# A change to a kernel

A Trainium2 kernel in raw Bass. Each change is traced through the code before it is run; then its result is given, and at the end why.

## The inputs

The reference program's inputs, by name, type and shape:

~~~text
x: float32 [8, 256, 512]
ctx_2048: float32 [8, 256, 512]
mask_BxSx4224_bf0: bool [8, 256, 1056]
mask_1xSxS2_ff0: float32 [1, 256, 256]
L0_xattn_wq: float32 [512, 512]
L0_xattn_wk: float32 [512, 512]
L0_xattn_wv: float32 [512, 512]
L0_xattn_wo: float32 [512, 512]
L0_ffn_gate_w: float32 [2048, 512]
L0_ffn_gate_b: float32 [2048]
L0_ffn_val_w: float32 [2048, 512]
L0_ffn_val_b: float32 [2048]
L0_ffn_out_w: float32 [512, 2048]
L0_ffn_out_b: float32 [512]
L1_xattn_Wq: float32 [512, 2048]
L1_xattn_bq: float32 [2048]
L1_xattn_Wk: float32 [512, 512]
L1_xattn_bk: float32 [512]
L1_xattn_Wv: float32 [512, 512]
L1_xattn_bv: float32 [512]
L1_xattn_Wo: float32 [2048, 512]
L1_xattn_qn_w: float32 [128]
L1_xattn_kn_w: float32 [128]
L1_ffn_router_w: float32 [8, 512]
L1_ffn_gate_w: float32 [8, 512, 352]
L1_ffn_up_w: float32 [8, 512, 352]
L1_ffn_down_w: float32 [8, 352, 512]
L1_ffn_s_gate_w: float32 [512, 704]
L1_ffn_s_gate_b: float32 [704]
L1_ffn_s_up_w: float32 [512, 704]
L1_ffn_s_up_b: float32 [704]
L1_ffn_s_down_w: float32 [704, 512]
L1_ffn_s_down_b: float32 [512]
~~~

## The kernel

This version passes the check below. Parts that the changes do not touch are left out, as marked.

~~~python
import math
from contextlib import ExitStack
import concourse.bass as bass
from concourse import mybir
ALU = mybir.AluOpType
ACT = mybir.ActivationFunctionType
AX = mybir.AxisListType
F32 = mybir.dt.float32
F32R = mybir.dt.float32r
BF16 = mybir.dt.bfloat16
U32 = mybir.dt.uint32
P = 128
D = 512
KD = D // P
# ... lines 15 to 19 left out
def after(engine, semaphore, count):
    if count > 0:
        engine.wait_ge(semaphore, count)
# ... lines 23 to 68 left out
class Last:
    def __init__(self, mem, sems, T, E, I):
# ... lines 71 to 74 left out
        self.sdb = mem.take("r_sdb", [P, D])
# ... lines 76 to 90 left out
class Keep:
    def __init__(self, sb, T, W, CH):
# ... lines 93 to 96 left out
        self.identb, self.magic = sb("f_identb", [P, P], BF16), sb("f_magic", [P, 1])
# ... lines 98 to 102 left out
class KeysValues:
    def __init__(self, mem):
        self.wk, self.wv = mem.pair("kv_wk", [P, KD, D]), mem.pair("kv_wv", [P, KD, D])
        self.cT = [mem.pair(f"kv_cT{j}", [P, KD, P]) for j in range(3)]
        self.end = mem.offset
class Prepared:
    def __init__(self, sb, T, NR):
        self.ax, self.qx, self.sx, self.sg, self.sv, self.rg, self.rrest = (
            sb("f0_" + n, [P, T]) for n in ("ax", "qx", "sx", "sg", "sv", "rg", "rrest"))
        self.r6 = sb("f0_r6", [P, T, NR], BF16)
    def place(self, mem, H, XS):
        self.bv, self.xn = mem.take("f0_bv", [P, H]), mem.take("f0_xn", [P, XS, D])
        self.xq = [mem.take(f"f0_xq{j}", [P, D], BF16) for j in range(2)]
        self.bo = mem.take("f0_bo", [P, D])
        self.rT = [mem.take(f"f0_rT{j}", [P, P], BF16) for j in range(3)]
        self.end = mem.offset
def attention0(nc, banks, X, eps, ident, ones, low, mid, high, keep, kv, x_dram, ctx_dram, ctxT_dram, w_dram, B, S, ahead,
               wk1_dram, wv1_dram, f_dram, gb_dram):
    T = B * S // P
    QT = S // P
    KT = 2 * QT
    SCALE = float(D) ** -0.5
    NR = 6
# ... lines 126 to 129 left out
    with Phase(nc) as ctx:
        def sem(name):
            return ctx.semaphore("a0_" + name)
# ... lines 133 to 135 left out
        wo = low.pair("a0_wo", [P, KD, D])
        kT = low.pair("a0_kT", [P, KD, 2 * S])
        V = low.pair("a0_V", [P, KT, D])
        xn = low.take("a0_xn", [P, QT, D])
        wq, wk, wv = (high.pair("a0_" + n, [P, KD, D]) for n in ("wq", "wk", "wv"))
# ... lines 141 to 144 left out
        cTraw, craw = mid.take("a0_cTraw", [P, KD, S]), mid.take("a0_craw", [P, QT, D])
        wraw = [mid.take(f"a0_wraw{j}", [P, KD, D]) for j in range(2)]
# ... lines 147 to 153 left out
        grow = wraw[1][0:NR, :, :].rearrange("p k n -> p (k n)")
# ... lines 155 to 178 left out
        def _(sp):
# ... lines 180 to 184 left out
            for j in range(2):
                cols = slice(j * D // 2, (j + 1) * D // 2)
# ... lines 187 to 197 left out
            for i in range(B):
# ... lines 199 to 211 left out
                if i * PER == PIECES:
                    sp.wait_ge(s_abs, PIECES)
                    sp.dma_start(grow, gb_dram.partition_broadcast(NR)).then_inc(s_grow, 16)
                    sp.dma_start(wraw[0][:], wv1_dram).then_inc(s_wv1, 16)
        @block.gpsimd
        def _(pool):
# ... lines 218 to 225 left out
            def gate_rows():
# ... lines 227 to 230 left out
                pool.tensor_copy(gb6[0:NR, :], grow).then_inc(s_gpart, 1)
                pool.wait_ge(s_gpart, 2)
                pool.tensor_tensor(grow, grow, gb6[0:NR, :], ALU.subtract).then_inc(s_gpart, 1)
# ... lines 234 to 242 left out
            pool.tensor_copy(keep.identb[:], ident[:])
# ... lines 244 to 264 left out
        def _(act):
            def query_weights(b):
                act.wait_ge(s_wq[b // 2], 16)
                cols = slice(b * P, (b + 1) * P)
                act.activation(wq.hi[:, :, cols], wraw[0][:, :, cols], ACT.Copy).then_inc(s_wqhi, 1)
            def weights(j):
                act.wait_ge(s_w[j], 16)
                act.activation(W[j].hi[:], wraw[j % 2][:], ACT.Copy).then_inc(s_whi, 1)
            def transposed_x(i):
                for t in range(QT):
                    act.wait_ge(tr.mm, i * QT + t + 1)
                    act.activation(xT.hi[:, :, t * P:(t + 1) * P],
                                   bank[6 + t][:].rearrange("p (k s) -> p k s", k=KD), ACT.Copy).then_inc(tr.hi, 1)
            def context_keys(i):
                act.wait_ge(s_cT, i * 16 + 16)
                act.activation(kT.hi[:, :, 0:S], cTraw[:], ACT.Copy).then_inc(s_cThi, 1)
            def context_values(i):
                act.wait_ge(s_c, i * 16 + 16)
                act.activation(V.hi[:, 0:QT, :], craw[:], ACT.Copy).then_inc(s_chi, 1)
            def projected(i, f, dst, b0, scale):
                for m in range(2):
                    act.wait_ge(f.mm, i * 2 + m + 1)
                    act.activation(dst[:, 2 * m:2 * m + 2, :], bank[b0 + m][:].rearrange("p (k s) -> p k s", k=2),
                                   ACT.Copy, scale=scale).then_inc(f.hi, 1)
# ... lines 289 to 292 left out
            def values(i):
                for t in range(QT):
                    act.wait_ge(v.mm, i * QT + t + 1)
                    act.activation(V.hi[:, QT + t, :], bank[6 + t][:], ACT.Copy).then_inc(v.hi, 1)
# ... lines 297 to 302 left out
            def turn(i, more):
                if more:
                    transposed_x(i + 1)
                else:
                    act.wait_ge(v.mm, B * QT)
                    act.wait_ge(ahead.ctx_loaded, 16)
                    for t in range(2):
                        act.activation(kv.cT[t].hi[:], ahead.ctx[:, :, t * P:(t + 1) * P], ACT.Copy).then_inc(s_ckhi, 1)
# ... lines 311 to 318 left out
                for t in range(QT):
                    act.wait_ge(pt.mm, i * QT + t + 1)
                    act.activation(pT.hi[:, :, t * P:(t + 1) * P],
                                   bank[4 + t][:].rearrange("p (k s) -> p k s", k=KT), ACT.Copy).then_inc(pt.hi, 1)
# ... lines 323 to 326 left out
                for m in range(2):
# ... lines 328 to 330 left out
                    act.activation(oT.hi[:, 2 * m:2 * m + 2, :],
                                   bank[2 + m][:].rearrange("p (k s) -> p k s", k=2), ACT.Copy).then_inc(o.hi, 1)
# ... lines 333 to 353 left out
            act.activation(kv.wk.hi[:], ahead.raw[:], ACT.Copy).then_inc(s_kvhi, 1)
            act.wait_ge(s_wv1, 16)
            act.wait_ge(k.mm, 2 * B)
            act.activation(kv.wv.hi[:], wraw[0][:], ACT.Copy).then_inc(s_kvhi, 1)
# ... lines 358 to 559 left out
def keys_values_ternary(nc, banks, X, eps, ident, ahead, keep, kv, prep, stored, W, rstd, f_dram, bias_dram, ctxT_dram, bk_dram,
                        bv_dram, qn_dram, kn_dram, k_dram, v_dram, B, S, G):
    T = B * S // P
# ... lines 563 to 569 left out
    READY = 2
    with Phase(nc) as ctx:
        def sem(name):
            return ctx.semaphore("kv_" + name)
        mem = Region(nc, keep.base)
        kst, vst = mem.take("kv_kst", [P, 2, G, S]), mem.take("kv_vst", [P, 2, QT, D])
        kf = [mem.take(f"kv_kf{j}", [P, G, HD]) for j in range(2)]
        ksq = [mem.take(f"kv_ksq{j}", [P, G, HD]) for j in range(2)]
        bk = mem.take("kv_bk", [P, D])
# ... lines 579 to 586 left out
        bv = sb("bv", [P, D])
# ... lines 588 to 598 left out
        s_v, s_vf = sem("v_product"), sem("v_staged")
# ... lines 600 to 602 left out
        s_bias, s_xn, s_ax, s_qx, s_sx, s_sg, s_rg, s_rp, s_xr = (sem(n) for n in (
# ... lines 604 to 645 left out
        def _(pool):
            def context_lo(t):
                pool.wait_ge(s_chi, t + 1 - READY)
# ... lines 649 to 657 left out
            context_lo(READY)
# ... lines 659 to 664 left out
            for j in range(3):
                pool.memset(prep.rT[j][:], 0.0)
        @block.scalar
        def _(act):
            def context_hi(t):
                b = t // QT
                act.wait_ge(s_c[b % 2], (b // 2 + b % 2) * 16)
                if t >= 3:
                    act.wait_ge(s_v, t - 2)
                src = cTraw[b % 2][:, :, t % QT * P:(t % QT + 1) * P]
                act.activation(cT[t % 3].hi[:], src, ACT.Copy).then_inc(s_chi, 1)
# ... lines 676 to 682 left out
            def keys_out(t):
# ... lines 684 to 687 left out
                act.activation(kst[:, b % 2, :, t % QT * P:(t % QT + 1) * P],
                               ktb[t % 2][:].rearrange("p (g s) -> p g s", g=G), ACT.Copy, scale=wn[:]).then_inc(s_kev, 1)
# ... lines 690 to 694 left out
            def round_x(t):
                act.wait_ge(s_sx, 1)
                act.activation(prep.xn[:, t, :], prep.xn[:, t, :], ACT.Identity, bias=magic[:],
                               scale=prep.sx[:, t:t + 1]).then_inc(s_xr, 1)
            context_hi(READY)
# ... lines 700 to 723 left out
        def _(dve):
# ... lines 725 to 737 left out
            def values_out(t):
                b = t // QT
                dve.wait_ge(s_v, t + 1)
# ... lines 741 to 763 left out
            def scales():
                c = slice(0, PREP)
                r6, rrest = prep.r6, prep.rrest
# ... lines 767 to 775 left out
                dve.tensor_copy(r6[:, c, 0:2], prep.rg[:, c].unsqueeze(2).broadcast_to([P, PREP, 2])).then_inc(s_rp, 1)
                dve.tensor_copy(r6[:, c, 3], prep.rg[:, c]).then_inc(s_rp, 1)
                dve.wait_ge(s_rp, 2)
                dve.tensor_tensor(rrest[:, c], prep.rg[:, c], r6[:, c, 0], ALU.subtract).then_inc(s_rp, 1)
                dve.wait_ge(s_rp, 3)
                dve.tensor_copy(r6[:, c, 2:5:2], rrest[:, c].unsqueeze(2).broadcast_to([P, PREP, 2])).then_inc(s_rp, 1)
                dve.wait_ge(s_rp, 4)
                dve.tensor_tensor(r6[:, c, 5], rrest[:, c], r6[:, c, 4], ALU.subtract).then_inc(s_rp, 1)
            def quantised_x(t):
                dve.wait_ge(s_xr, t + 1)
                dve.tensor_scalar(prep.xq[t][:], prep.xn[:, t, :], ROUND, 127.0, ALU.subtract, ALU.min)
# ... lines 787 to 817 left out
        def _(pe):
            def keys(t):
                after(pe, s_clo, t + 1 - READY)
# ... lines 821 to 831 left out
            def values(t):
# ... lines 833 to 836 left out
                last.then_inc(s_v, 1)
# ... lines 838 to 849 left out
def ffn0_attention1(nc, banks, X, eps, ident, ones, limit, W, keep, prep, stored, rstd, x1T_dram, ahead, first, wq1,
                    wq_dram, wo_dram, mask_dram, bq_dram, k_dram, v_dram, last, last_drams, B, S, G):
    T = B * S // P
    H = W[0].shape[2]
    NH = H // 512
# ... lines 855 to 857 left out
    READY = 2
    XS = 2 * GT
    HALF = H // 2
    NR = 6
# ... lines 862 to 872 left out
    with Phase(nc) as ctx:
        def sem(name):
            return ctx.semaphore("f0_" + name)
# ... lines 876 to 878 left out
        bv, xn, xq, bo, rT = prep.bv, prep.xn, prep.xq, prep.bo, prep.rT
        ax, qx, sx, sg, sv, rg, r6, rrest = (prep.ax, prep.qx, prep.sx, prep.sg, prep.sv, prep.rg, prep.r6, prep.rrest)
        gamma, rgamma, gb6, mv, identb, magic = keep.gamma, keep.rgamma, keep.gb6, keep.mv, keep.identb, keep.magic
# ... lines 882 to 884 left out
        x1n = [mem.take(f"f0_x1n{j}", [P, D]) for j in range(2)]
        hq = mem.take("f0_hq", [P, H], BF16)
        sc = [over.take(f"a1_scores{j}", [P, CT, S]) for j in range(2)]
        over.offset += 4 * XS * D
        V = [first.V, over.pair("a1_V", [P, CT, HD])]
        over = Region(nc, keep.slab)
        q = [over.pair(f"a1_q{j}", [P, C]) for j in range(2)]
        sq = [over.take(f"a1_sq{j}", [P, C]) for j in range(2)]
        K = [first.K, over.pair("a1_K", [P, C])]
        assert over.offset <= keep.slab + 2 * KD * H
        over = Region(nc, prep.end)
        oT = over.pair("a1_oT", [P, HG, C])
        pT = [over.pair(f"a1_pT{b}", [P, QT, S]) for b in range(NB)]
        wo = over.pair("a1_wo", [P, HG, D])
        assert over.offset == mem.offset
        sb = lambda name, shape, dt=F32: mem.take("a1_" + name, shape, dt)
        bqg = [first.bqg, sb("bqg", [P, HG])]
        ssq = sb("ssq", [P, HG, CT])
        qhalf = sb("qhalf", [P, CT])
        rq = sb("rq", [P, HG, CT])
        nmax, den, rden = (sb(n, [P, 2, CT]) for n in ("nmax", "den", "rden"))
        assert mem.offset <= last.limit
        sb = lambda name, shape, dt=F32: mem.take("f0_" + name, shape, dt)
        gs = [sb(f"gs{j}", [P, 512]) for j in range(2)]
        xqT = [sb(f"xqT{j}", [P, KD, P], BF16) for j in range(3)]
        vv = [sb(f"vv{j}", [P, 512]) for j in range(2)]
        ahalf = sb("ahalf", [P, T, 2])
        ah, qh, sh, so = (sb(n, [P, T]) for n in ("ah", "qh", "sh", "so"))
        mhalf = sb("mhalf", [P, 1])
        stats1, mv1 = sb("stats1", [P, T, 6]), sb("mv1", [P, T, 2])
        ve1, rstd1, nmr1 = (sb(n, [P, T]) for n in ("ve1", "rstd1", "nmr1"))
        assert mem.offset <= limit
        wq = [first.wq, wq1]
        wraw, xT, mask, bq = ahead.raw, first.xT, first.mask, first.bq
        gb, vb, x1b, fob, xb = banks[0:2], banks[2:4], banks[5], banks[4:8:2], banks[7][:].bitcast(BF16)
        qb, scb, ptb, ob, ssb = banks[0:2], banks[2:4], banks[4:6], banks[6], banks[7]
        s_id = sem("constants")
        s_xn, s_ax, s_qx, s_sx, s_sg, s_rg, s_rp = (sem(n) for n in (
            "xn", "absmax_x", "step_x", "scale_x", "product_scales", "gate_rscale", "gate_rscale_parts"))
        s_xr, s_xq, s_xT, s_rT, s_xTc, s_bo = (sem(n) for n in (
            "x_rounded", "xq", "xqT_product", "rT_product", "xqT_copied", "out_bias_added"))
        s_g, s_gs, s_v, s_vv, s_h = (sem(n) for n in ("gate", "silu", "val", "val_biased", "h"))
        s_half, s_ah, s_qh, s_sh, s_so, s_hr, s_hq = (sem(n) for n in (
            "absmax_half", "absmax_h", "step_h", "scale_h", "out_scale", "h_rounded", "hq"))
        s_st1, s_mv1, s_ve1, s_rstd1, s_nmr1, s_x1n, s_x1T, s_x1hi, s_x1lo = (sem(n) for n in (
            "next_stats", "next_mean_var", "next_var_eps", "next_rstd", "next_shift", "next_xn", "next_xT", "next_xT_hi",
            "next_xT_lo"))
        s_x1st = [sem(f"next_xT{j}_stored") for j in range(2)]
        s_raw, s_fhi, s_flo = sem("next_loaded"), sem("next_w_hi"), sem("next_w_lo")
        s_chunk = [sem(f"next_chunk{c}_loaded") for c in range(2)]
        s_hT, s_fout, s_fadded = sem("hqT_transposed"), sem("out"), sem("added")
        s_const, s_bqg = sema("constants"), sema("group_bias")
        s_wload = ctx.queue_semaphore("a1_w_loaded")
        s_wqhi, s_wqlo, s_wohi, s_wolo = sema("wq_hi"), sema("wq_lo"), sema("wo_hi"), sema("wo_lo")
        s_kraw, s_vraw = (ctx.queue_semaphore(f"a1_{n}_loaded") for n in "KV")
        s_khi, s_klo, s_vhi, s_vlo = (sema(n) for n in ("k_hi", "k_lo", "v_hi", "v_lo"))
        s_xc = [ctx.queue_semaphore(f"a1_x{j}_loaded") for j in range(2)]
        fq, ft, fo = (Flow(ctx, nc, "a1_" + n) for n in ("q", "pT", "oT"))
        s_sq, s_ssq, s_ssqc, s_rq = sema("q_squared"), sema("q_sum"), sema("q_sum_copied"), sema("q_rstd")
        s_sc, s_masked, s_nmax, s_exp, s_rden, s_p = (sema(n) for n in (
            "scores", "masked", "nmax", "exp", "rden", "probs"))
        s_out, s_added = sema("out"), sema("added")
        s_lstats, s_lmv, s_lve, s_lhalf = sema("last_stats"), sema("last_mean_var"), sema("last_var_eps"), sema("halves")
        ctx.start()
        block = ctx.enter_context(nc.Block())
        @block.sync
        def _(sp):
            def chunk(c):
                for n, x in enumerate((xT[c].hi, xT[c].lo)):
                    sp.dma_start(f32(x[:]), x1T_dram[n][:, :, c * C:(c + 1) * C]).then_inc(s_chunk[c], 16)
            def hidden_transposed(t):
                sp.wait_ge(s_hq, t + 1)
# ... lines 957 to 962 stand in the diff
                sp.dma_start(x1T_dram[0][:, :, cols], f32(x1T[t % 2].hi[:])).then_inc(s_x1st[t % 2], 16)
                sp.dma_start(x1T_dram[1][:, :, cols], f32(x1T[t % 2].lo[:])).then_inc(s_x1st[t % 2], 16)
            def keys_values(n):
                g, c = n // NC, n % NC
                if n > 1:
                    sp.wait_ge(s_klo, n - 1)
                sp.dma_start(first.Kraw.rearrange("p (a n) -> p a n", a=1),
                             k_dram[:, g:g + 1, c * C:(c + 1) * C]).then_inc(s_kraw, 16)
# ... lines 971 to 977 stand in the diff
                sp.wait_ge(s, count * 32)
            sp.dma_start(first.Kraw.rearrange("p (a n) -> p a n", a=1), k_dram[:, 0:1, 0:C]).then_inc(s_raw, 16)
            sp.dma_start(first.Vraw, v_dram[:, 0:C // P, 0:P]).then_inc(s_raw, 16)
            for t in range(T):
                if t == T - 2:
                    sp.wait_ge(s_xq, T - READY)
                    for j in range(2):
# ... lines 985 to 990 stand in the diff
            for j in range(2):
                sp.wait_ge(s_x1st[j], CT * 32)
            chunk(1)
            sp.wait_ge(s_flo, len(first.splits))
            keys_values(1)
            for t in range(T - 4, T):
                next_stored(t)
            for j in range(2):
                sp.wait_ge(s_x1st[j], T // 2 * 32)
            gw, uw, rw_dram, sdb_dram, gb_dram, ub_dram = last_drams
            sp.dma_start(last.rw[:], rw_dram).then_inc(last.small_loaded, 16)
            sp.dma_start(last.sdb[:], sdb_dram.partition_broadcast(P)).then_inc(last.small_loaded, 16)
            sp.dma_start(last.gbias[:], gb_dram).then_inc(last.small_loaded, 16)
            sp.dma_start(last.ubias[:], ub_dram).then_inc(last.small_loaded, 16)
            sp.dma_start(last.g[:], gw).then_inc(last.weights_loaded, 16)
            sp.dma_start(last.u[:], uw).then_inc(last.weights_loaded, 16)
            for n in range(G * NC):
                if n and n + 1 < G * NC:
                    keys_values(n + 1)
                if n + 2 < G * NC:
                    c = (n + 2) % NC
                    sp.wait_ge(fq.mm, (n + 1) * HG)
                    for m, x in enumerate((xT[n % 2].hi, xT[n % 2].lo)):
                        sp.dma_start(f32(x[:]), x1T_dram[m][:, :, c * C:(c + 1) * C]).then_inc(s_xc[n % 2], 16)
        @block.gpsimd
        def _(pool):
            pool.memset(mhalf[:], -0.5).then_inc(s_id, 1)
            pool.wait_ge(s_id, 1)
            def product_scales(g):
                c = slice(*GROUPS[g])
                pool.wait_ge(s_sx, g)
                pool.tensor_scalar(sg[:, c], qx[:, c], gamma[:, 0:1], None, ALU.mult).then_inc(s_sg, 1)
# ... lines 1023 to 1025 left out
                for n in (0, 1, 3):
                    pool.tensor_copy(r6[:, c, n], rg[:, c]).then_inc(s_rp, 1)
                pool.wait_ge(s_rp, 7 * g - 4)
                pool.tensor_tensor(rrest[:, c], rg[:, c], r6[:, c, 0], ALU.subtract).then_inc(s_rp, 1)
                pool.wait_ge(s_rp, 7 * g - 3)
                for n in (2, 4):
                    pool.tensor_copy(r6[:, c, n], rrest[:, c]).then_inc(s_rp, 1)
                pool.wait_ge(s_rp, 7 * g - 1)
                pool.tensor_tensor(r6[:, c, 5], rrest[:, c], r6[:, c, 4], ALU.subtract).then_inc(s_rp, 1)
# ... lines 1035 to 1064 left out
            for n in range(T):
                for j in range(NH):
                    if j == 1 and n % GT == 2 and n // GT + 1 < len(GROUPS):
                        product_scales(n // GT + 1)
                    u = n * NH + j
# ... lines 1070 to 1075 left out
                after(pool, s_xn, n + 1 - GT)
                pool.tensor_tensor(X[:, n, :], X[:, n, :], bo[:], ALU.add).then_inc(s_bo, 1)
                if n >= 3:
                    next_rstd(n - 3)
                if 6 <= n < 6 + len(first.splits):
                    pair, raw = first.splits[n - 6]
                    pool.wait_ge(s_fhi, n - 5)
                    pool.tensor_tensor(pair.lo[:], raw, f32(pair.hi[:]), ALU.subtract).then_inc(s_flo, 1)
            pool.wait_ge(s_flo, len(first.splits))
            pool.dma_start(wraw[:], wo_dram[:, 0:HG, :]).then_inc(s_wload, 16)
            for t in range(T - 3, T):
                next_rstd(t)
            rstd(0, 0)
            rstd(1, 1)
            for u in range(G * U):
                g, i, n = u // U, u % U, u // HG
                if u + 2 < G * U:
                    rstd(u + 2, i + 2)
                if i == 0:
                    wo_lo(g)
                if i == U // 2 and g + 1 < G:
                    wq_lo(g + 1)
                if n + 1 < G * NC:
                    if i % HG == 0:
                        keys_lo(n + 1)
                    if i % HG == 1:
                        values_lo(n + 1)
            pool.wait_ge(s_lve, 1)
            pool.tensor_tensor(last.rstd[:, 0:T - CT], last.ve[:, 0:T - CT], last.mhalf[:, 0:T - CT], ALU.pow)
        @block.scalar
        def _(act):
            def round_x(t):
# ... lines 1108 to 1119 stand in the diff
                after(act, s_h, max(u - 1, 0))
                act.activation(gs[u % 2][:], gb[u % 2][:], ACT.Silu, scale=sg[:, t:t + 1]).then_inc(s_gs, 1)
            def round_h(t):
                act.wait_ge(s_sh, t + 1)
                act.activation(h[t % 2][:], h[t % 2][:], ACT.Identity, bias=magic[:], scale=sh[:, t:t + 1]).then_inc(s_hr, 1)
            def next_norm(t):
                act.wait_ge(s_nmr1, t + 1)
                after(act, s_x1T, max(t - 1, 0))
                act.activation(x1n[t % 2][:], X[:, t, :], ACT.Identity, bias=nmr1[:, t:t + 1],
                               scale=rstd1[:, t:t + 1]).then_inc(s_x1n, 1)
            def next_hi(t):
                act.wait_ge(s_x1T, t + 1)
                after(act, s_x1st[t % 2], t // 2 * 32)
                act.activation(x1T[t % 2].hi[:], x1b[:].rearrange("p (k s) -> p k s", k=KD), ACT.Copy).then_inc(s_x1hi, 1)
            def wq_hi(g):
                act.wait_ge(s_wload, g * 32)
                after(act, fq.mm, (g - 1) * U)
                after(act, fq.lo, (g - 1) * U)
                act.activation(wq[g % 2].hi[:], wraw[:], ACT.Copy).then_inc(s_wqhi, 1)
                act.activation(bqg[g % 2][:], bq[:, g * HG:(g + 1) * HG], ACT.Copy).then_inc(s_bqg, 1)
            def wo_hi(g):
                act.wait_ge(s_wload, g * 32 + 16)
                for s in s_x1st if g == 0 else ():
                    act.wait_ge(s, T // 2 * 32)
                after(act, s_out, g * NC * CT)
                act.activation(wo.hi[:], wraw[:], ACT.Copy).then_inc(s_wohi, 1)
            def keys_hi(n):
                act.wait_ge(s_kraw, n * 16)
                after(act, s_sc, (n - 1) * HG)
                act.activation(K[n % 2].hi[:], first.Kraw, ACT.Copy).then_inc(s_khi, 1)
            def values_hi(n):
                act.wait_ge(s_vraw, n * 16)
                after(act, fo.mm, (n - 1) * HG)
                act.activation(V[n % 2].hi[:], first.Vraw, ACT.Copy).then_inc(s_vhi, 1)
            def queries(u, g, i, begin=False):
                act.wait_ge(fq.mm, u + 1)
                if not begin:
                    act.wait_ge(s_ssq, u - 1)
                if g:
                    act.wait_ge(s_bqg, g)
                b = bqg[g % 2][:, i % HG:i % HG + 1]
                act.activation(sq[i % 2][:], qb[i % 2][:], ACT.Square, bias=b).then_inc(s_sq, 1)
                act.activation(q[i % 2].hi[:], qb[i % 2][:], ACT.Identity, bias=b).then_inc(fq.hi, 1)
            def exp(u, i):
                for t in range(CT):
                    act.wait_ge(s_nmax, u * NB + t // QT + 1)
                    row = sc[i % 2][:, t, :]
                    act.activation(row, row, ACT.Exp, bias=nmax[:, i % 2, t:t + 1],
                                   accum_out=den[:, i % 2, t:t + 1]).then_inc(s_exp, 1)
            def transposed(u):
                for b in range(NB):
                    act.wait_ge(ft.mm, u * NB + b + 1)
                    act.activation(pT[b].hi[:], ptb[b][:].rearrange("p (k s) -> p k s", k=QT), ACT.Copy).then_inc(ft.hi, 1)
            def output(u, n, i):
                act.wait_ge(fo.mm, u + 1)
# ... lines 1175 to 1182 stand in the diff
                    round_h(n - 1)
                silu(n, 1)
                if n >= 5:
                    next_hi(n - 5)
                if n + 2 < T:
                    round_x(n + 2)
                silu(n, 2)
                silu(n, 3)
# ... lines 1191 to 1197 stand in the diff
                    act.activation(pair.hi[:], raw, ACT.Copy).then_inc(s_fhi, 1)
                if n == 8:
                    act.activation(first.bqg[:], first.bq[:, 0:first.bqg.shape[1]], ACT.Copy)
            round_h(T - 1)
            next_hi(T - 5)
            next_norm(T - 4)
            queries(0, 0, 0, True)
            next_hi(T - 4)
            next_norm(T - 3)
            queries(1, 0, 1, True)
            next_hi(T - 3)
            exp(0, 0)
            next_norm(T - 2)
            queries(2, 0, 2)
            next_hi(T - 2)
            next_norm(T - 1)
            next_hi(T - 1)
            for u in range(G * U):
                g, i, n = u // U, u % U, u // HG
                transposed(u)
                if u + 1 < G * U:
                    exp(u + 1, i + 1)
                if u + 3 < G * U:
                    queries(u + 3, (u + 3) // U, i + 3)
                if i == 0:
                    wo_hi(g)
                if i == U // 2 and g + 1 < G:
                    wq_hi(g + 1)
                if n + 1 < G * NC:
                    if i % HG == 0:
                        keys_hi(n + 1)
                    if i % HG == 1:
                        values_hi(n + 1)
                output(u, n, i)
        @block.vector
        def _(dve):
            def norm(t):
                dve.tensor_scalar(xn[:, t % XS, :], X[:, t, :], mv[:, t, 0:1], rstd[:, t:t + 1], ALU.subtract,
                                  ALU.mult).then_inc(s_xn, 1)
            def largest(g):
                a, b = GROUPS[g]
                dve.wait_ge(s_xn, b - GT)
                dve.tensor_reduce(ax[:, a:b], xn[:, a % XS:a % XS + b - a, :], AX.X, ALU.max,
                                  apply_absolute_value=True).then_inc(s_ax, 1)
            def scales(g):
                c = slice(*GROUPS[g])
                n = c.stop - c.start
                dve.wait_ge(s_ax, g)
                dve.tensor_scalar(qx[:, c], ax[:, c], 1e-5, 1.0 / 127, ALU.max, ALU.mult).then_inc(s_qx, 1)
                dve.wait_ge(s_qx, g)
# ... lines 1248 to 1254 stand in the diff
                dve.wait_ge(s_v, u + 1)
                after(dve, s_h, max(u - 1, 0))
                dve.scalar_tensor_tensor(vv[u % 2][:], vb[u % 2][:], sv[:, t:t + 1], bv[:, j * 512:(j + 1) * 512],
                                         ALU.mult, ALU.add).then_inc(s_vv, 1)
            def largest_half(t, i):
                dve.wait_ge(s_h, t * NH + NH // 2 * (i + 1))
                dve.tensor_reduce(ahalf[:, t, i:i + 1], h[t % 2][:, i * HALF:(i + 1) * HALF], AX.X, ALU.max,
                                  apply_absolute_value=True).then_inc(s_half, 1)
            def scale_h(t):
                c = slice(t, t + 1)
                dve.wait_ge(s_half, 2 * t + 2)
                dve.tensor_tensor(ah[:, c], ahalf[:, t, 0:1], ahalf[:, t, 1:2], ALU.max).then_inc(s_ah, 1)
                dve.wait_ge(s_ah, t + 1)
                dve.tensor_scalar(qh[:, c], ah[:, c], 1e-5, 1.0 / 127, ALU.max, ALU.mult).then_inc(s_qh, 1)
                dve.wait_ge(s_qh, t + 1)
                dve.reciprocal(sh[:, c], qh[:, c]).then_inc(s_sh, 1)
                dve.tensor_scalar(so[:, c], qh[:, c], gamma[:, 2:3], None, ALU.mult).then_inc(s_so, 1)
            def quantised_h(t):
                dve.wait_ge(s_hr, t + 1)
                after(dve, s_hT, 16 * t)
                dve.tensor_scalar(hq[:], h[t % 2][:], ROUND, 127.0, ALU.subtract, ALU.min).then_inc(s_hq, 1)
            def ffn_add(t):
                dve.wait_ge(s_fout, t + 1)
                dve.wait_ge(s_bo, t + 1)
                dve.wait_ge(s_so, t + 1)
                dve.scalar_tensor_tensor(X[:, t, :], fob[t % 2][:], so[:, t:t + 1], X[:, t, :], ALU.mult,
                                         ALU.add).then_inc(s_fadded, 1)
            def next_stats(t):
                dve.wait_ge(s_fadded, t + 1)
                dve.bn_stats(stats1[:, t, :], X[:, t, :]).then_inc(s_st1, 1)
            def next_mean(t):
# ... lines 1286 to 1392 left out
            scores(0, 0)
            maxima(0, 0)
            next_lo(T - 3)
            next_shift(T - 2)
            queries(2, 2)
            square_sums(1, 1)
            next_lo(T - 2)
            next_shift(T - 1)
            scores(1, 1)
            maxima(1, 1)
            next_lo(T - 1)
            normalise(0, 0)
            for u in range(G * U):
                i, n = u % U, u // HG
                if u + 2 < G * U:
                    square_sums(u + 2, i + 2)
                transposed(u)
                if u + 1 < G * U:
                    normalise(u + 1, i + 1)
                if u + 2 < G * U:
                    scores(u + 2, i + 2)
                if u + 3 < G * U:
                    queries(u + 3, i + 3)
                if u + 2 < G * U:
                    maxima(u + 2, i + 2)
                if n > (G - 1) * NC:
                    statistics(n - 1, (n % NC - 1) * CT + i % HG)
                    if u == G * U - 1:
                        dve.wait_ge(s_lmv, T - CT)
                        dve.tensor_scalar(last.ve[:, 0:T - CT], last.mv[:, 0:T - CT, 1], LN_EPS, None, ALU.add).then_inc(s_lve, 1)
                output(u, i)
                if i % HG == HG - 1:
# ... lines 1425 to 1438 stand in the diff
                for k in range(KD):
                    last = pe.transpose(x1b[:, k * P:(k + 1) * P], x1n[t % 2][:, k * P:(k + 1) * P], ident[:])
# ... lines 1441 to 1446 stand in the diff
                    after(pe, s_gs, max(u - 1, 0))
                    pe.matmul(gb[u % 2][:], rT[t % 3][:], gb6[:, cols], start=True, stop=False)
                    for c in range(KD):
                        last = pe.matmul(gb[u % 2][:], xqT[t % 3][:, c, :], wg[:, c, cols], start=False, stop=c == KD - 1)
                    last.then_inc(s_g, 1)
                    after(pe, s_vv, max(u - 1, 0))
                    for c in range(KD):
                        last = pe.matmul(vb[u % 2][:], xqT[t % 3][:, c, :], wv[:, c, cols], start=c == 0, stop=c == KD - 1)
                    last.then_inc(s_v, 1)
            def down(t):
                pe.wait_ge(s_hT, t * 16 + 16)
                after(pe, s_fadded, t - 1)
                for c in range(KH):
                    last = pe.matmul(fob[t % 2][:], hqT[t % 2][:, c, :], fwo[:, c, :], start=c == 0, stop=c == KH - 1)
                last.then_inc(s_fout, 1)
            def queries(u, begin=False):
                g, n, i, h = u // U, u // HG, u % U, u % HG
                if g and i == 0:
                    pe.wait_ge(s_wqlo, g)
                if begin:
                    pe.wait_ge(s_gs, T * NH - 1 + u)
                    pe.wait_ge(s_chunk[0], 32)
                    pe.wait_ge(s_flo, len(first.splits))
                else:
                    pe.wait_ge(fq.lo, u - 1)
                if n == 1 and h == 0:
                    pe.wait_ge(s_chunk[1], 32)
                if n >= 2 and h == 0:
                    pe.wait_ge(s_xc[n % 2], n // 2 * 32)
                for k in range(KD):
                    last = matmul3(pe, qb[i % 2][:], part(wq[g % 2], slice(None), k, slice(h * HD, (h + 1) * HD)),
                                   part(xT[n % 2], slice(None), k), k == 0, k == KD - 1)
                last.then_inc(fq.mm, 1)
            def square_sums(u, i):
                pe.wait_ge(s_sq, u + 1)
                if u == 0:
                    pe.wait_ge(s_xTc, T)
                after(pe, s_ssqc, u)
                for t in range(CT):
                    last = pe.matmul(ssb[:, t:t + 1], sq[i % 2][:, t * P:(t + 1) * P], ones[:, 0:1], start=True,
                                     stop=True)
                last.then_inc(s_ssq, 1)
            def scores(u):
                i, n = u % U, u // HG
                c = n % NC
                pe.wait_ge(fq.lo, u + 1)
                if u == 0:
                    pe.wait_ge(s_vv, T * NH)
                after(pe, s_masked, u * CT)
                if n and i % HG == 0:
                    pe.wait_ge(s_klo, n)
                for b in range(NB):
                    for t in range(QT):
                        r = b * QT + t
                        last = matmul3(pe, scb[b][:, t * S:(t + 1) * S],
                                       part(q[i % 2], slice(None), slice(r * P, (r + 1) * P)),
                                       part(K[c % 2], slice(None), slice(b * S, (b + 1) * S)), True, True)
                last.then_inc(s_sc, 1)
            def transposed(u, n, i):
                if u == 0:
                    pe.wait_ge(s_x1lo, T)
                    pe.wait_ge(s_fadded, T - 1)
                if i % HG == 0:
                    after(pe, s_added, n * CT)
                for b in range(NB):
                    for t in range(QT):
                        r = b * QT + t
                        pe.wait_ge(s_p, u * CT + r + 1)
                        for k in range(QT):
                            last = pe.transpose(ptb[b][:, k * S + t * P:k * S + (t + 1) * P],
                                                sc[i % 2][:, r, k * P:(k + 1) * P], ident[:])
                    last.then_inc(ft.mm, 1)
            def output(u):
                i, n = u % U, u // HG
                v = V[n % 2]
                if n and i % HG == 0:
                    pe.wait_ge(s_vlo, n)
                if u == 0:
                    pe.wait_ge(s_fadded, T)
                after(pe, fo.lo, u)
                for b in range(NB):
                    pe.wait_ge(ft.lo, u * NB + b + 1)
                    for k in range(QT):
                        last = matmul3(pe, ob[:, b * S:(b + 1) * S], part(v, slice(None), b * QT + k),
                                       part(pT[b], slice(None), k), k == 0, k == QT - 1)
                last.then_inc(fo.mm, 1)
            def project(u, n):
                pe.wait_ge(fo.lo, u)
                for t0 in range(0, CT, 2):
                    for heads in (range(HG - 1), range(HG - 1, HG)):
                        for t in (t0, t0 + 1):
                            if t0:
                                pe.wait_ge(s_added, n * CT + t - 1)
                            pe.wait_ge(fo.lo, u + (1 if HG - 1 in heads else 0))
                            for k in heads:
                                last = matmul3(pe, ptb[t % 2][:], part(oT, slice(None), k, slice(t * P, (t + 1) * P)),
# ... lines 1543 to 1550 stand in the diff
                    next_xT(n - 5)
                up(n, range(1, NH))
# ... lines 1553 to 1559 stand in the diff
            next_xT(T - 4)
            queries(1, True)
            down(T - 1)
            square_sums(0, 0)
            next_xT(T - 3)
            scores(0)
            queries(2)
            square_sums(1, 1)
            next_xT(T - 2)
            scores(1)
            next_xT(T - 1)
            for u in range(G * U):
                g, i, n = u // U, u % U, u // HG
                if i % HG == 0 and u + 2 < G * U:
                    square_sums(u + 2, i + 2)
                transposed(u, n, i)
                if i % HG and u + 2 < G * U:
                    square_sums(u + 2, i + 2)
                if u + 3 < G * U:
                    queries(u + 3)
                if u + 2 < G * U:
                    scores(u + 2)
                output(u)
                if i % HG == HG - 1:
                    if i == HG - 1:
                        pe.wait_ge(s_wolo, g + 1)
                    project(u, n)
class Expert:
    def __init__(self, g, u, d):
        self.g, self.u, self.d = g, u, d
def feed_forward1(nc, banks, X, ident, ones, area, limit, last, weight, slot, group_expert, token, gw_dram, uw_dram, dw_dram, xn_dram,
                  xn_rows, xT_dram, y_dram, y_rows, out_dram, T, E, I, ND, NS):
# ... lines 1592 to 1618 left out
    with Phase(nc) as ctx:
        def sem(name):
            return ctx.semaphore("r_" + name)
        mem = Region(nc, area)
        expert_pair = lambda r, n: Expert(r.pair(n + "_wg", [P, KD, I]), r.pair(n + "_wu", [P, KD, I]),
                                          r.pair(n + "_wd", [P, M, D]))
        expert_raw = lambda r, n: Expert(r.take(n + "_g", [P, KD, I]), r.take(n + "_u", [P, KD, I]),
                                         r.take(n + "_d", [P, M, D]))
        pair0 = expert_pair(mem, "e0")
        raw0 = Expert(last.g, last.u, mem.take("raw0_d", [P, M, D]))
        xn_at = mem.offset
        xn = [mem.take(f"r_xn{j}", [P, D]) for j in range(CT)]
# ... lines 1631 to 1644 left out
        y = [mem.take(f"m_y{j}", [P, D]) for j in range(3)]
        small_at = mem.offset
        rowhot = Region(nc, xn_at).take("r_rowhot", [P, T * TOP, P], BF16)
        xg = [Region(nc, xn_at + j * 4 * D).take(f"m_xg{j}", [P, D]) for j in range(XG)]
        YG = 4
        yg_mem = [Region(nc, xn_at), Region(nc, small_at)]
        yg = [[yg_mem[j // 2].take(f"e_yg{j}{n}", [P, D]) for n in range(TOP)] for j in range(YG)]
# ... lines 1652 to 1666 left out
        before = sb("before", [P, P])
# ... lines 1668 to 1852 left out
        def _(act):
            def gate_hi(w):
# ... lines 1855 to 1864 left out
                act.activation(pairs[w % 2].g.hi[:], raws[raw_of(w)].g[:], ACT.Copy).then_inc(s_ghi, 1)
            def up_hi(w):
                act.activation(pairs[w % 2].u.hi[:], raws[raw_of(w)].u[:], ACT.Copy).then_inc(s_uhi, 1)
            def down_hi(w):
# ... lines 1869 to 1875 left out
                act.activation(dst[:, 0:full, :], src[:, 0:full, :], ACT.Copy).then_inc(s_dhi, 1)
                r = (slice(0, tail), full)
                act.activation(dst[r], src[r], ACT.Copy).then_inc(s_dhi, 1)
            def transposed(t):
                act.wait_ge(tr.mm, t + 1)
                act.activation(xc[t // CT].hi[:, :, t % CT * P:(t % CT + 1) * P],
                               tb[t % 2][:].rearrange("p (k s) -> p k s", k=KD), ACT.Copy).then_inc(tr.hi, 1)
            def logit_rows(c):
                act.wait_ge(s_lg, c + 1)
                after(act, s_log, max(c - 1, 0))
                act.activation(lg[c % 2][:], yb[0][0:2 * E, :], ACT.Copy).then_inc(s_lgc, 1)
# ... lines 1887 to 1892 left out
            def shared_hi(v):
# ... lines 1894 to 1898 left out
                act.activation(h.hi[r, m, :], hf[q][r, :], ACT.Copy).then_inc(s_hi, 1)
            def routed_xT(n):
# ... lines 1901 to 1903 left out
                act.activation(xT[n % 2].hi[:], mtb[:].rearrange("p (k s) -> p k s", k=KD), ACT.Copy).then_inc(mt.hi, 1)
# ... lines 1905 to 1908 left out
            def routed_hT(n):
# ... lines 1910 to 1912 left out
                act.activation(hT[n % 2].hi[:], hb[:, 0:M * P].rearrange("p (m s) -> p m s", m=M), ACT.Copy).then_inc(ht.hi, 1)
            act.wait_ge(last.small_loaded, 64)
            act.activation(rw2[:, :, 0:E], rw[:], ACT.Copy).then_inc(s_rw, 1)
# ... lines 1916 to 2271 left out
            def transpose(t):
                pe.wait_ge(s_xn, t + 1)
                if t >= 2:
                    pe.wait_ge(tr.lo, t - 1)
                for k in range(KD):
                    last = pe.transpose(tb[t % 2][:, k * P:(k + 1) * P], xn[t % CT][:, k * P:(k + 1) * P], ident[:])
                last.then_inc(tr.mm, 1)
# ... lines 2279 to 2428 left out
def program(nc, a, out, stop=4):
    B, S, _ = a["x"].shape
    T = B * S // P
    with ExitStack() as ctx:
        outer = ctx.enter_context(Phase(nc))
        X = ctx.enter_context(nc.sbuf_tensor("X", [P, T, D], F32))
# ... lines 2435 to 2437 left out
        banks = [ctx.enter_context(nc.psum_tensor(f"bank{j}", [P, 512], F32)) for j in range(8)]
# ... lines 2439 to 2453 left out
        v_dram = nc.dram_tensor("V", (P, T, D), F32, kind="Internal").ap()
        x1T_dram = [nc.dram_tensor(f"x1T_{n}", (P, KD, B * S), F32, kind="Internal").ap() for n in ("hi", "lo")]
        E, I = a["rwT"].shape[1], a["egw"].shape[2]
        top = nc.sbuf_usable_end // 64 * 64 - LAST
        last = Last(Region(nc, top), outer.queue_semaphore, T, E, I)
        with Phase(nc) as cx:
            sb = lambda name, shape, dt=F32: cx.enter_context(nc.sbuf_tensor(name, shape, dt))
            ahead = Ahead(sb("ahead_raw", [P, KD, D]), sb("ahead_ctx", [P, KD, S]),
                          cx.queue_semaphore("ahead_raw_loaded"), cx.queue_semaphore("ahead_ctx_loaded"))
            stored = [cx.queue_semaphore(f"kv{j}_stored") for j in range(3)]
            H = a["gwT"].shape[1]
# ... lines 2465 to 2469 left out
            W = [place("f_wg", [P, KD, H], BF16, 0), place("f_wv", [P, KD, H], BF16, size // 3),
                 place("f_wo", [P, H // P, D], BF16, 2 * (size // 3))]
# ... lines 2472 to 2497 left out
        if stop >= 4:
# ... lines 2499 to 2503 left out
            xn_dram = dram("xn", (B * S, D), F32)
            y_dram = dram("y_routed", (NT * P, D), F32)
# ... lines 2506 to 2524 left out
    E, _, I = g("L1_ffn_gate_w").shape
# ... lines 2526 to 2561 left out
~~~

## The check

Each version is built for the chip and then run in the instruction-level simulator with its race detector on. The run must end, and the outputs must be finite and agree with the reference within bounds. A version can fail by a data race, a semaphore race, a deadlock, NaN or inf, wrong values, a read of memory that it has not written, or a refusal by the build. The simulator fills memory that was never written with NaN and refuses most reads of bytes that still belong to an earlier tile. The race detector takes semaphore waits and drains, with what follows from them, as order. Queue order serves between TensorE's matmuls and transposes, except in the row-tile case below; on another engine it does not order a compute instruction's write after an earlier compute instruction's read, whatever the distance. It also counts as data races, when nothing orders them, two engines on one PSUM bank and 32-partition quadrant, reads included; two matmuls from different row tiles of one tiling mode into one bank and quadrant; and two Pool instructions in which different Q7 cores both read or both write the same 16 partitions, the cores being counted from each operand's start partition. A wait on an engine's compute instruction covers its earlier compute instructions. Most reads of SBUF or PSUM bytes last written under another tensor's name are refused, padding included.

## Change 1, to the kernel above

~~~diff
--- before.py
+++ after.py
@@ -957,6 +957,10 @@
                 if t >= 2:
                     sp.wait_ge(s_fout, t - 1)
                 sp.dma_start_transpose(hqT[t % 2][:], hq[:]).then_inc(s_hT, 16)
+            def rows_transposed(t):
+                after(sp, s_xq, t + 1 - READY)
+                after(sp, s_v, (t - 2) * NH)
+                sp.dma_start_transpose(xqT[t % 3][:], xq[t % 2][:]).then_inc(s_xT, 16)
             def next_stored(t):
                 cols = slice(t * P, (t + 1) * P)
                 sp.wait_ge(s_x1lo, t + 1)
@@ -971,7 +975,10 @@
                 if n > 1:
                     sp.wait_ge(s_vlo, n - 1)
                 sp.dma_start(first.Vraw, v_dram[:, c * CT:(c + 1) * CT, g * HD:(g + 1) * HD]).then_inc(s_vraw, 16)
+            rows_transposed(0)
+            rows_transposed(1)
             sp.dma_start(ahead.raw[:], wq_dram[:, :, 0:D]).then_inc(s_raw, 16)
+            rows_transposed(2)
             sp.dma_start(first.mask[:], mask_dram).then_inc(s_raw, 16)
             sp.dma_start(first.bq[:], bq_dram).then_inc(s_raw, 16)
             for s, count in zip(stored, (B // 2, B // 2 - 1, 1)):
@@ -985,6 +992,8 @@
                         sp.wait_ge(s_x1st[j], CT // 2 * 32)
                     chunk(0)
                 hidden_transposed(t)
+                if t + 3 < T:
+                    rows_transposed(t + 3)
                 if t >= 4:
                     next_stored(t - 4)
             sp.wait_ge(s_v, T * NH)
@@ -1108,12 +1117,11 @@
                 after(act, s_sx, group(t))
                 row = xn[:, t % XS, :]
                 act.activation(row, row, ACT.Identity, bias=magic[:], scale=sx[:, t:t + 1]).then_inc(s_xr, 1)
-            def xT_copy(t):
+            def rT_copy(t):
                 if t >= 3:
                     act.wait_ge(s_v, (t - 2) * NH)
                 act.wait_ge(s_rT, t + 1)
-                act.activation(rT[t % 3][0:NR, :], xb[0:NR, D:D + P], ACT.Copy)
-                act.activation(xqT[t % 3][:], xb[:, 0:D].rearrange("p (k s) -> p k s", k=KD), ACT.Copy).then_inc(s_xTc, 1)
+                act.activation(rT[t % 3][0:NR, :], xb[0:NR, 0:P], ACT.Copy).then_inc(s_xTc, 1)
             def silu(t, j):
                 u = t * NH + j
                 act.wait_ge(s_g, u + 1)
@@ -1175,8 +1183,8 @@
                 if i % HG == 0:
                     after(act, s_out, n * CT)
                 act.activation(oT.hi[:, i % HG, :], ob[:], ACT.Copy).then_inc(fo.hi, 1)
-            xT_copy(0)
-            xT_copy(1)
+            rT_copy(0)
+            rT_copy(1)
             for n in range(T):
                 silu(n, 0)
                 if n >= 1:
@@ -1191,7 +1199,7 @@
                 if n >= 4:
                     next_norm(n - 4)
                 if n + 2 < T:
-                    xT_copy(n + 2)
+                    rT_copy(n + 2)
                 if 5 <= n < 5 + len(first.splits):
                     pair, raw = first.splits[n - 5]
                     act.wait_ge(s_raw, 80)
@@ -1248,7 +1256,7 @@
                 dve.reciprocal(sx[:, c], qx[:, c]).then_inc(s_sx, 1)
             def quantised_x(t):
                 dve.wait_ge(s_xr, t + 1 - READY)
-                after(dve, s_xT, max(t - 1, 0))
+                after(dve, s_xT, 16 * (t - 1))
                 dve.tensor_scalar(xq[t % 2][:], xn[:, t % XS, :], ROUND, 127.0, ALU.subtract, ALU.min).then_inc(s_xq, 1)
             def val(t, j):
                 u = t * NH + j
@@ -1425,14 +1433,10 @@
                     add(n, n % NC)
         @block.tensor
         def _(pe):
-            def x_transposed(t):
-                after(pe, s_xq, t + 1 - READY)
+            def r_transposed(t):
                 after(pe, s_xTc, t)
-                for c in range(KD):
-                    last = pe.transpose(xb[:, c * P:(c + 1) * P], xq[t % 2][:, c * P:(c + 1) * P], identb[:])
-                last.then_inc(s_xT, 1)
                 after(pe, s_rp, group(t) * 7)
-                pe.transpose(xb[0:NR, D:D + P], r6[:, t, :], identb[:]).then_inc(s_rT, 1)
+                pe.transpose(xb[0:NR, 0:P], r6[:, t, :], identb[:]).then_inc(s_rT, 1)
             def next_xT(t):
                 pe.wait_ge(s_x1n, t + 1)
                 after(pe, s_x1lo, t)
@@ -1441,6 +1445,7 @@
                 last.then_inc(s_x1T, 1)
             def up(t, quarters):
                 pe.wait_ge(s_xTc, t + 1)
+                pe.wait_ge(s_xT, 16 * t + 16)
                 for j in quarters:
                     u = t * NH + j
                     cols = slice(j * 512, (j + 1) * 512)
@@ -1543,8 +1548,8 @@
                                                part(wo, slice(None), k), k == 0, k == HG - 1)
                             if HG - 1 in heads:
                                 last.then_inc(s_out, 1)
-            x_transposed(0)
-            x_transposed(1)
+            r_transposed(0)
+            r_transposed(1)
             for n in range(T):
                 up(n, range(1))
                 if n >= 5:
@@ -1553,7 +1558,7 @@
                 if n >= 2:
                     down(n - 2)
                 if n + 2 < T:
-                    x_transposed(n + 2)
+                    r_transposed(n + 2)
             next_xT(T - 5)
             down(T - 2)
             queries(0, True)
~~~

### Trace

1. Hunks in order.
- SP gains `rows_transposed(t)`: waits on `s_xq` and `s_v`, then a DMA transpose of `xq[t % 2]` into `xqT[t % 3]`, `s_xT` +16.
- SP start: `rows_transposed(0)`, `(1)`, the `wq_dram` load, `rows_transposed(2)`.
- SP loop: `rows_transposed(t + 3)` after `hidden_transposed(t)`.
- Act: `xT_copy` becomes `rT_copy`, reading only `xb[0:NR, 0:P]` (bank 7); the write of `xqT` goes.
- Act call sites renamed (start and loop).
- DVE `quantised_x`: wait on `s_xT` goes from `max(t - 1, 0)` to `16 * (t - 1)`.
- PE: `r_transposed` keeps only the `r6` transpose, now at columns 0:P; the four `xq` transposes and the `s_xq` wait go.
- PE `up`: adds `s_xT >= 16 * t + 16`.
- PE call sites renamed (start and loop).

2. Operands. `xq` is bf16 `[P, D]`, `xqT` is bf16 `[P, KD, P]`, both in SBUF, issued from SP. The Trainium skill's DMA page allows a 2-byte transpose into SBUF from SP or ACT with partitions a multiple of 16; 128 rows satisfy it. `hidden_transposed` issues the same form on the same queue, so there is one transposing stream among the printed lines. `xb` is bank 7 as bf16; moving the six rows to columns 0:P stays inside the bank. The operand forms are legal.

3. Does anything read `xqT` bytes not yet written? `up(t)` is the reader. The old copy wrote all of `[P, KD, P]`; the transpose writes all of it too, under the same name. `xq[0]` and `xq[1]` come from `quantised_x` in the earlier phase, and `prep` is shared by name. The `after` calls for t = 0 and 1 have counts -1 and 0, so no wait is emitted; the previous phase supplies the data, as it did for the removed PE transposes. Placement of `xqT` is partly unprinted, but the old Act copy wrote the same bytes early with no wait on `stored`.

4. Bank 7 after the change. `r_transposed(t)` writes after `after(pe, s_xTc, t)`, hence after `rT_copy(t-1)` has read. `rT_copy(t)` reads after `s_rT >= t + 1`. The later user `square_sums(0, 0)` waits `s_xTc >= T`. No two engines meet there. `rT[t % 3]` is rewritten for t = 3 after `s_v >= NH`, so `up(0)` has read it. Closed.

5. Is there a cycle through SP? `rows_transposed(2)` waits `s_xq >= 1`, which is `quantised_x(2)`, needing `round_x(2)`. Act does that at n = 0 after `silu(0, 1)`, which needs `up(0)`; that needs `s_xT >= 16` from transposes already issued. The wait on `s_v` is count 0. For a middle trip, SP trip t = 4 runs `hidden_transposed(4)`, needing `round_h(4)` at Act n = 5, then `rows_transposed(7)`, needing `s_xq >= 6` (`round_x(7)`, also Act n = 5) and `s_v >= 5 * NH`. PE wants transpose 7 at n = 7. The following `next_stored(0)` needs `next_hi(0)`, also at n = 5. In the last trips, t = T-4 issues transpose T-1, before the `s_xq >= T - 2` wait of t = T-2, which `quantised_x(T-1)` satisfies. No cycle appears in the printed lines.

6. Write-after-read on the buffers by intended counts. `rows_transposed(t)` writes `xqT[t % 3]` after `s_v >= (t - 2) * NH`, so `up(t - 3)` is done. `quantised_x(t)` rewrites `xq[t % 2]` after `s_xT >= 16 * (t - 1)`, meant to say transposes 0 to t-2 are finished. At t = 2 that is 16, meant to be transpose 0 alone. The counts are right if transposes finish one at a time.

7. Do they finish one at a time? SP issues `rows_transposed(0)` and then `rows_transposed(1)` with no wait of any kind between them. Both carry `.then_inc(s_xT, 16)` on the one semaphore. The Trainium skill's DMA page says that a DMA's 16 is made of separate increments by up to 16 engines, that completion is not first-in-first-out per issuing engine, and that with two DMAs in flight on one semaphore a partial wait can pass on the later one's increments. So `up(0)`'s `pe.wait_ge(s_xT, 16)` can be met by some increments of transpose 0 and some of transpose 1, or by transpose 1 entirely. `quantised_x(2)` waits for the same 16 and then overwrites `xq[0]`, which transpose 0 may still be reading.

8. Does something later serialise them? `rows_transposed(2)` waits `s_xq >= 1`, reached only after `s_xT >= 16`, so up to 16 increments may be outstanding when it starts. Then `up(1)` waits 32 with transposes 1 and 2 in flight. In general transpose t needs only 16 * (t - 1), leaving t-1 and t together. The ambiguity recurs, and at t = 0 and 1 it is present on every schedule.

9. Does the kernel elsewhere wait on a partial DMA count? `s_hT` is shared by every hidden transpose, but `quantised_h(t)` waits `s_hT >= 16 * t` before `hidden_transposed(t)` can issue, so just one is in flight. `s_raw` is waited for at its total 80, `s_chunk[c]` at 32, `small_loaded` at 64, and `s_x1st[j]` only at the sum of both stores. `s_kraw` is serialised by `s_klo`. The new `s_xT` waits are the first printed ones in this phase that split two in-flight DMAs sharing a semaphore.

10. Weighing. Legality, bank 7, coverage and progress all close. The open place is `s_xT`: `up(0)` and `quantised_x(2)` wait for 16 while two unordered DMAs can both supply it. The data race on `xqT[0]` and `xq[0]` follows from that same ambiguous wait, so the semaphore race is met first. Forecast: a semaphore race on `s_xT` is reported; the residual doubt is whether the simulator orders same-queue transposes.

Verdict before the run: it fails with a semaphore race (chance of passing: 13 in 100).

### Result

The version failed with a semaphore race.

~~~text
SemaphoreRace: PE (I-9655) waits for semaphore $119 f0_xqT_product >= 16, which can be met by SP (I-4461) (incremented it to 16) and also by SP (I-4462) (incremented it to 32): on hardware the wait may pass after either.
~~~

## Trying a fix

Step 7 found this: PE's wait is `up(0)`, and I-4461 and I-4462 are `rows_transposed(0)` and `rows_transposed(1)`. One count per transpose in flight would repair it. Two semaphores by parity suffice, because `quantised_x(t)` holds transpose t back until transpose t-2 has finished.

~~~diff
--- before.py
+++ after.py
@@ -922,6 +922,7 @@
         s_xn, s_ax, s_qx, s_sx, s_sg, s_rg, s_rp = (sem(n) for n in (
             "xn", "absmax_x", "step_x", "scale_x", "product_scales", "gate_rscale", "gate_rscale_parts"))
-        s_xr, s_xq, s_xT, s_rT, s_xTc, s_bo = (sem(n) for n in (
-            "x_rounded", "xq", "xqT_product", "rT_product", "xqT_copied", "out_bias_added"))
+        s_xr, s_xq, s_rT, s_xTc, s_bo = (sem(n) for n in (
+            "x_rounded", "xq", "rT_product", "xqT_copied", "out_bias_added"))
+        s_xT = [sem(f"xqT{j}_transposed") for j in range(2)]
         s_g, s_gs, s_v, s_vv, s_h = (sem(n) for n in ("gate", "silu", "val", "val_biased", "h"))
         s_half, s_ah, s_qh, s_sh, s_so, s_hr, s_hq = (sem(n) for n in (
@@ -961,5 +962,5 @@
                 after(sp, s_xq, t + 1 - READY)
                 after(sp, s_v, (t - 2) * NH)
-                sp.dma_start_transpose(xqT[t % 3][:], xq[t % 2][:]).then_inc(s_xT, 16)
+                sp.dma_start_transpose(xqT[t % 3][:], xq[t % 2][:]).then_inc(s_xT[t % 2], 16)
             def next_stored(t):
                 cols = slice(t * P, (t + 1) * P)
@@ -1257,5 +1258,5 @@
             def quantised_x(t):
                 dve.wait_ge(s_xr, t + 1 - READY)
-                after(dve, s_xT, 16 * (t - 1))
+                after(dve, s_xT[t % 2], t // 2 * 16)
                 dve.tensor_scalar(xq[t % 2][:], xn[:, t % XS, :], ROUND, 127.0, ALU.subtract, ALU.min).then_inc(s_xq, 1)
             def val(t, j):
@@ -1446,5 +1447,5 @@
             def up(t, quarters):
                 pe.wait_ge(s_xTc, t + 1)
-                pe.wait_ge(s_xT, 16 * t + 16)
+                pe.wait_ge(s_xT[t % 2], t // 2 * 16 + 16)
                 for j in quarters:
                     u = t * NH + j
~~~

Transpose t+2 adds to the semaphore of transpose t only after `quantised_x(t + 2)` has waited for all of transpose t, so no later increment can stand in for a counted one. `up(t)` waits for t // 2 + 1 transposes of its parity and `quantised_x(t)` for t // 2, both exact. One more semaphore is used. The remaining risk is a fault hidden behind this one, such as the unprinted placement of `xqT` against memory still in use when the phase starts. Chance of passing: 77 in 100.

The patched version passed the check.

The run confirms that two semaphores by parity suffice; the patched version was not run on a chip. The patch cures the fault and gives up nothing: all transposes stay on SP, and two may still be in flight. Another place to mend is `rows_transposed`, where SP could wait for the previous transpose's full count before issuing, at the price of that overlap. The placement of `xqT`, which the forecast names as a risk, rests on left-out lines.

## Why change 1 failed

The rule that decides the case comes from the Trainium skill's page on DMA bandwidth and descriptors: a wait for part of the total on a semaphore shared by DMAs in flight can pass before the earlier one has landed.

Before the change, TensorE made these transposes and Act the copies. Each of the two counts rose by one per finished step of one engine, in its order, so a count named its tile.

A chip could be harmed: `up(0)` could read `xqT[0]` before it has landed, and `quantised_x(2)` could overwrite `xq[0]` while it is being read.

The trace in hindsight. The forecast was right. Step 7 decided it, and step 8's counts hold: transpose 2 needs only `s_xq >= 1`, hence `s_xT >= 16`, while 32 may be due. Step 3 took the contents of `prep.xq` and the placement of `xqT` partly on left-out lines, and step 5 was limited to printed ones; the patched version's pass showed no fault there. The result settles step 10's doubt: the checker does not take issue order on the SP queue as completion order for these transposes. Neither ambiguous wait of step 7 remains in the patched version.

To carry over. When an engine copy is replaced by DMAs that share one completion semaphore, check for each wait below the total issued whether an increment that it does not count can arrive early. Such an increment is safe when it is ordered after the wait, or after the increments that the wait counted. If it is ordered after neither, the count does not say which transfer landed.
